# Reordering the two-phase GNN + FFN schedule across the scalar, tensor and vector queues: peeled first pair, reshaped last pairs, earlier message and transpose evacuation, later missed-edge count

A Trainium2 kernel in raw Bass, reviewed for correctness before it was run.

## The reference

~~~python
import numpy as np
import jax
import jax.numpy as jnp
def _softmax(x, axis=-1):
    return jax.nn.softmax(x, axis=axis)
def _gelu(x):
    return jax.nn.gelu(x, approximate=True)
def _silu(x):
    return jax.nn.silu(x)
def _sigmoid(x):
    return jax.nn.sigmoid(x)
def _layernorm(x, axis=-1, eps=1e-05):
    m = jnp.mean(x, axis=axis, keepdims=True)
    v = jnp.var(x, axis=axis, keepdims=True)
    return (x - m) / jnp.sqrt(v + eps)
def _scatter_add(tgt, idx, src, axis=0):
    return tgt.at[idx].add(src)
def _segment_sum(src, seg, n):
    return jax.ops.segment_sum(src, seg, n)
kernel_name = 'mk_gnn_ffn_d1_gnn_r8_e90bd3'
def setup_inputs(seed: int=0):
    np.random.seed(seed)
    _w = jnp.asarray
    def _rec_inputs():
        import jax
        import jax.numpy as jnp
        _gk = jax.random.key(seed)
        x = -8.776e-05 + 1 * jax.random.normal(jax.random.fold_in(_gk, 1), (1250, 512), jnp.float32)
        src = jax.random.randint(jax.random.fold_in(_gk, 2), (20000,), 0, 1250, jnp.int32)
        dst = jax.random.randint(jax.random.fold_in(_gk, 3), (20000,), 0, 1250, jnp.int32)
        _o = jnp.argsort(dst, stable=True)
        src = src[_o]
        dst = dst[_o]
        return (x, src, dst)
    x, src, dst = _rec_inputs()
    def _L0_gnn_setup():
        import jax, jax.numpy as jnp
        import numpy as np
        N_NODES = 1250
        N_EDGES = 20000
        DIM = 512
        LN_EPS = 1e-05
        key = jax.random.key(seed)
        ks = jax.random.split(key, 6)
        scale = 1.0 / np.sqrt(DIM)
        h = jax.random.normal(ks[0], (N_NODES, DIM), dtype=jnp.float32)
        edge_index = jax.random.randint(ks[1], (2, N_EDGES), 0, N_NODES, dtype=jnp.int32)
        W_self = jax.random.normal(ks[2], (DIM, DIM), dtype=jnp.float32) * scale
        b_self = jnp.zeros((DIM,), dtype=jnp.float32)
        W_neigh = jax.random.normal(ks[3], (DIM, DIM), dtype=jnp.float32) * scale
        b_neigh = jnp.zeros((DIM,), dtype=jnp.float32)
        ln_gamma = jnp.ones((DIM,), dtype=jnp.float32)
        ln_beta = jnp.zeros((DIM,), dtype=jnp.float32)
        return {'h': h, 'edge_index': edge_index, 'W_self': W_self, 'b_self': b_self, 'W_neigh': W_neigh, 'b_neigh': b_neigh, 'ln_gamma': ln_gamma, 'ln_beta': ln_beta}
    _L0_gnn_all = _L0_gnn_setup()
    _L0_gnn_in = {k: v for k, v in _L0_gnn_all.items() if k in ('W_self', 'b_self', 'W_neigh', 'b_neigh', 'ln_gamma', 'ln_beta')}
    del _L0_gnn_all
    def _L0_ffn_setup():
        import jax, jax.numpy as jnp
        import numpy as np
        E = 64
        K = 2
        CAP = 512
        H = 512
        FFN = 256
        B, S = (8, 512)
        key = jax.random.key(seed)
        ks = jax.random.split(key, 6)
        hidden_states = jax.random.normal(ks[0], (B, S, H), dtype=jnp.float32)
        router_w = jax.random.normal(ks[1], (E, H), dtype=jnp.float32) * (0.01 / np.sqrt(H))
        w1 = jax.random.normal(ks[2], (FFN, H), dtype=jnp.float32) * (1.0 / np.sqrt(H))
        b1 = jnp.zeros((FFN,), dtype=jnp.float32)
        w2 = jax.random.normal(ks[3], (H, FFN), dtype=jnp.float32) * (1.0 / np.sqrt(FFN))
        b2 = jnp.zeros((H,), dtype=jnp.float32)
        return {'hidden_states': hidden_states, 'router_w': router_w, 'w1': w1, 'b1': b1, 'w2': w2, 'b2': b2}
    _L0_ffn_all = _L0_ffn_setup()
    _L0_ffn_in = {k: v for k, v in _L0_ffn_all.items() if k in ('router_w', 'w1', 'b1', 'w2', 'b2')}
    del _L0_ffn_all
    return {'x': x, 'src': src, 'dst': dst, 'L0_gnn_W_self': _L0_gnn_in['W_self'], 'L0_gnn_b_self': _L0_gnn_in['b_self'], 'L0_gnn_W_neigh': _L0_gnn_in['W_neigh'], 'L0_gnn_b_neigh': _L0_gnn_in['b_neigh'], 'L0_gnn_ln_gamma': _L0_gnn_in['ln_gamma'], 'L0_gnn_ln_beta': _L0_gnn_in['ln_beta'], 'L0_ffn_router_w': _L0_ffn_in['router_w'], 'L0_ffn_w1': _L0_ffn_in['w1'], 'L0_ffn_b1': _L0_ffn_in['b1'], 'L0_ffn_w2': _L0_ffn_in['w2'], 'L0_ffn_b2': _L0_ffn_in['b2']}
def reference(x, src, dst, L0_gnn_W_self, L0_gnn_b_self, L0_gnn_W_neigh, L0_gnn_b_neigh, L0_gnn_ln_gamma, L0_gnn_ln_beta, L0_ffn_router_w, L0_ffn_w1, L0_ffn_b1, L0_ffn_w2, L0_ffn_b2):
    import jax
    import jax.numpy as jnp
    def _L0_gnn_ref(h, edge_index, W_self, b_self, W_neigh, b_neigh, ln_gamma, ln_beta):
        import jax, jax.numpy as jnp
        import numpy as np
        N_NODES = 1250
        N_EDGES = 20000
        DIM = 512
        LN_EPS = 1e-05
        n = h.shape[0]
        src = edge_index[0]
        dst = edge_index[1]
        msg = h[dst] @ W_neigh.T + b_neigh
        neigh = jax.ops.segment_sum(msg, src, num_segments=n)
        deg = jax.ops.segment_sum(jnp.ones(src.shape, h.dtype), src, num_segments=n)
        deg = jnp.maximum(deg, 1.0)
        neigh = neigh / deg[:, None]
        out = jax.nn.relu(h @ W_self.T + b_self + neigh)
        x = h + out
        mean = jnp.mean(x, axis=-1, keepdims=True)
        var = jnp.mean(jnp.square(x - mean), axis=-1, keepdims=True)
        return (x - mean) * jax.lax.rsqrt(var + LN_EPS) * ln_gamma + ln_beta
    def _L0_ffn_ref(hidden_states, router_w, w1, b1, w2, b2):
        import jax, jax.numpy as jnp
        import numpy as np
        E = 64
        K = 2
        CAP = 512
        H = 512
        FFN = 256
        B, S = (8, 512)
        orig_shape = hidden_states.shape
        x = hidden_states.reshape(-1, orig_shape[-1])
        T = x.shape[0]
        N = T * K
        logits = jnp.einsum('th,eh->te', x, router_w)
        probs_full = jax.nn.softmax(logits, axis=-1)
        probs, idx = jax.lax.top_k(probs_full, K)
        flat_e = idx.reshape(-1)
        flat_p = probs.reshape(-1)
        order = jnp.argsort(flat_e, stable=True)
        sorted_e = flat_e[order]
        counts = jnp.zeros((E,), jnp.int32).at[flat_e].add(1)
        offsets = jnp.concatenate([jnp.zeros((1,), jnp.int32), jnp.cumsum(counts)[:-1]])
        pos = jnp.arange(N, dtype=jnp.int32) - offsets[sorted_e]
        keep = pos < CAP
        slot = sorted_e * CAP + jnp.minimum(pos, CAP - 1)
        dest = jnp.where(keep, slot, E * CAP)
        tok = order // K
        buf = jnp.zeros((E * CAP + 1, x.shape[-1]), x.dtype).at[dest].set(x[tok])
        buf = buf[:-1]
        h = jax.nn.gelu(jnp.einsum('nh,fh->nf', buf, w1) + b1, approximate=False)
        y = jnp.einsum('nf,hf->nh', h, w2) + b2
        gate = jnp.where(keep, flat_p[order], 0.0)
        contrib = y[jnp.minimum(slot, E * CAP - 1)] * gate[:, None]
        out = jnp.zeros_like(x).at[tok].add(contrib)
        return out.reshape(orig_shape)
    edge_index = jnp.stack([src, dst])
    x = x + _L0_gnn_ref(_layernorm(x, axis=-1), edge_index, L0_gnn_W_self, L0_gnn_b_self, L0_gnn_W_neigh, L0_gnn_b_neigh, L0_gnn_ln_gamma, L0_gnn_ln_beta)
    x = x + _L0_ffn_ref(_layernorm(x, axis=-1)[None], L0_ffn_router_w, L0_ffn_w1, L0_ffn_b1, L0_ffn_w2, L0_ffn_b2)[0]
    return x
_drawn_inputs = setup_inputs
def setup_inputs(seed=0):
    import zlib
    import numpy as np
    out = dict(_drawn_inputs(seed))
    spreads = {'L0_gnn_b_self': (0.0, 0.1),
     'L0_gnn_b_neigh': (0.0, 0.1),
     'L0_gnn_ln_gamma': (1.0, 0.2),
     'L0_gnn_ln_beta': (0.0, 0.1),
     'L0_ffn_b1': (0.0, 0.8),
     'L0_ffn_b2': (0.0, 2.0)}
    factors = {'L0_ffn_router_w': 8.0, 'L0_ffn_w1': 5.804, 'L0_ffn_w2': 5.23}
    for name, (base, spread) in spreads.items():
        noise = np.random.default_rng([zlib.crc32(name.encode()), seed]).standard_normal(out[name].shape)
        drawn = base * np.exp(spread * noise) if base else spread * noise
        out[name] = jnp.asarray(drawn.astype(out[name].dtype))
    for name, factor in factors.items():
        out[name] = (out[name] * factor).astype(out[name].dtype)
    return out
~~~

## The kernel before

This version passed the check below.

Parts that the change does not touch are left out, as marked.

~~~python
import numpy as np
import concourse.bass as bass
from concourse import mybir
from contextlib import ExitStack
N_NODES, N_EDGES, DIM, FFN, EXPERTS, CAPACITY = 1250, 20000, 512, 256, 64, 512
LN_EPS = 1e-5
ROWS = 125
TILES = N_NODES // ROWS
PAIRS = TILES // 2
KC = DIM // 128
FC = FFN // 128
GROUP = 12
PARTS = 10
PART = N_NODES // PARTS
HOT_ROWS = GROUP * PARTS
PER_TILE = -(-ROWS // GROUP)
GROUPS = TILES * PER_TILE
DUOS = GROUPS // 2
QUADS = -(-GROUPS // 4)
QUAD_COLS = 4 * PART
HOT_SLOTS = 6
STAGE_SLOTS = 4
BEFORE = [0, 0, 1, 2, 1, 2, 1, 2, 2, 1]
AFTER = [0, 2, 2, 2, 2, 2, 2, 2, 2, 0]
HIDDEN_STEPS = [slice(0, 2 * ROWS)] * (PAIRS - 1) + [slice(0, ROWS), slice(ROWS, 2 * ROWS)]
BIAS_ROWS = 24
ALIGN = 8
WINDOW = 256
WCHUNKS = WINDOW // 128
STARTS = N_EDGES // ALIGN - WINDOW // ALIGN + 1
SAMPLES = N_EDGES // ALIGN // ROWS
ECHUNKS = N_EDGES // ROWS
ROUND = 1.5 * 2 ** 23
SRC_PARTS = [(0, 500), (500, 500), (1000, 250)]
SH, SW, SG, SF = 64.0, 256.0, 64.0, 16.0
def gnn_ffn(nc, x, windows, src, dst, w_neigh_t, w_self_t, biases, gamma, beta,
            router_t, w1_t, b1, w2_t, counts, out):
    f32, f16, i32, u32 = mybir.dt.float32, mybir.dt.float16, mybir.dt.int32, mybir.dt.uint32
    ALU, ACT, AX = mybir.AluOpType, mybir.ActivationFunctionType, mybir.AxisListType
# ... lines 40 to 43 left out
    with ExitStack() as ctx:
        def sb(name, shape, dt=f32):
            return ctx.enter_context(nc.sbuf_tensor(name, shape, dt))
        def bank(name):
            return ctx.enter_context(nc.psum_tensor(name, [128, 512], f32))
        def sem(name):
            return ctx.enter_context(nc.semaphore(name))
# ... lines 51 to 203 left out
        def _(sp):
# ... lines 205 to 228 left out
            for m in range(QUADS):
                groups = quad_groups(m)
                sp.wait_ge(counts_staged, m + 1)
                sp.dma_start(counts_dram[groups.start:groups.stop].rearrange("g (p n) -> p g n", p=HOT_ROWS),
                             count_stage[:, m % STAGE_SLOTS, 0:PART * len(groups)].rearrange("p (g n) -> p g n", g=len(groups)))\
                    .then_inc(counts_written[m % STAGE_SLOTS], 16)
                while tile < TILES and (4 * m >= PER_TILE * (tile + 1) or m == QUADS - 1):
                    for n in range(PER_TILE * tile // 4, (PER_TILE * (tile + 1) - 1) // 4 + 1):
                        sp.wait_ge(counts_written[n % STAGE_SLOTS], 16 * (n // STAGE_SLOTS + 1))
# ... lines 238 to 298 left out
        def _(act):
# ... lines 300 to 331 left out
            for t in range(TILES):
# ... lines 333 to 346 left out
                    split_hi(w1_raw[:], w1_hi[:])
                if t == 2:
                    act.wait_ge(wr_in, 16)
                    split_hi(wr_raw[:], wr_hi[:])
                if t == 3:
                    act.wait_ge(w2_in, 16)
                    split_hi(w2_raw[:], w2_hi[:])
            def turned_high(i):
                act.wait_ge(xT_made, i + 1)
                if i >= 2:
                    act.wait_ge(hid_made, i // 2)
                act.activation(xT_hi[:, :, i % 2, :], p_T[:, 0:KC * ROWS].rearrange("p (k n) -> p k n", k=KC),
                               ACT.Copy, scale=SH).then_inc(xT_hi_done, 1)
            def sum_squares(i, mean_sem, of, neg_mean, square, to, done):
                act.wait_ge(mean_sem, i + 1)
                act.activation(square[:, i % 2, :], of, ACT.Square, bias=neg_mean[:, i % 2, :],
                               accum_out=to[:, i % 2, :]).then_inc(done, 1)
            def squares_1(i):
                sum_squares(i, mean1_done, x1[:, i % 2, :], neg_mean1, square1, squares1, squares1_done)
            def squares_2(i):
                sum_squares(i, mean2_done, x_all[:, i, :], neg_mean2, square2, squares2, squares2_done)
            def exponentials(j):
                act.wait_ge(shifted_done, j + 1)
                act.activation(expd[:, :, :], shifted[:, :, :], ACT.Exp).then_inc(exp_done, 1)
            def gelus(n):
                tok = HIDDEN_STEPS[n]
                act.wait_ge(hid_made, n + 1)
                if n >= 1:
                    act.wait_ge(hid_done, n)
                for f in range(FC):
                    ins = act.activation(hid[:, f, tok], p_H[n][:, 2 * ROWS * f + tok.start:2 * ROWS * f + tok.stop],
                                         ACT.Gelu, bias=b1_col[:, f:f + 1], scale=1.0 / (SH * SW))
                ins.then_inc(gelu_done, 1)
            squares_1(0)
            squares_2(0)
            squares_1(1)
            turned_high(0)
            squares_2(1)
            squares_1(2)
            for j in range(PAIRS - 1):
                b = 2 * j
                if j >= 2:
                    turned_high(b)
                squares_2(b + 2)
                turned_high(b + 1)
                squares_1(b + 3)
                exponentials(j)
                if b + 4 < TILES:
                    squares_2(b + 3)
                    if j == 0:
                        turned_high(b + 2)
                        gelus(j)
                    squares_1(b + 4)
                if j >= 1:
                    gelus(j)
            squares_2(TILES - 1)
            turned_high(TILES - 2)
            turned_high(TILES - 1)
            exponentials(PAIRS - 1)
            gelus(PAIRS - 1)
            gelus(PAIRS)
        @block.tensor
        def _(pe):
            def products(bank_ap, pairs_, n_chunks, made, bias_pair=None):
                for k in range(n_chunks):
                    for m, (a, b) in enumerate(pairs_):
                        ins = pe.matmul(bank_ap, a(k), b(k), start=(k == 0 and m == 0),
                                        stop=(k == n_chunks - 1 and m == len(pairs_) - 1 and bias_pair is None))
                if bias_pair is not None:
                    ins = pe.matmul(bank_ap, *bias_pair, start=False, stop=True)
                if made is not None:
                    ins.then_inc(made, 1)
            def turn_h(t):
                pe.wait_ge(h_done, t + 1)
                if t >= 1:
                    pe.wait_ge(hT_lo_done, t)
                for k in range(KC):
                    ins = pe.transpose(p_T[:, ROWS * k:ROWS * (k + 1)], h_all[:, t, 128 * k:128 * (k + 1)],
                                       ident[0:ROWS, 0:ROWS])
                ins.then_inc(hT_made, 1)
            def h_times(t, w_hi, w_lo, n, bank_, made, first_lo=None):
                to = bank_[0:ROWS, :]
                for k in range(KC):
                    if first_lo is not None:
                        pe.wait_ge(w_lo_done, first_lo + k + 1)
                    pe.matmul(to, hT_hi[:, t % 2, k, :], w_hi[:, k, :], start=(k == 0), stop=False)
                    pe.matmul(to, hT_hi[:, t % 2, k, :], w_lo[:, k, :], start=False, stop=False)
                    pe.matmul(to, hT_lo[:, t % 2, k, :], w_hi[:, k, :], start=False, stop=False)
                if first_lo == 0:
                    pe.wait_ge(bias_scales_done, 2)
                    pe.wait_ge(bias_moved, 32)
                pe.matmul(to, sh_rows[:, :], bias[:, n, :], start=False, stop=True).then_inc(made, 1)
            def count(m):
                if m >= 2:
                    pe.wait_ge(counts_staged, m - 1)
                for g in quad_groups(m):
# ... lines 443 to 473 left out
                pe.wait_ge(gen_fix_added, TILES * TILES)
            def part_degrees(b):
                pe.wait_ge(counts_in[b], 16)
                for i in range(TILES):
                    ins = pe.matmul(p_D[0:ROWS, TILES * b + i:TILES * b + i + 1], adj[:, b, ROWS * i:ROWS * (i + 1)],
                                    ones[:, 0:1], start=True, stop=True)
                ins.then_inc(deg_made, 1)
            pe.wait_ge(const_done, 4)
            for k in range(SAMPLES):
                pe.wait_ge(below_done, 1 + k // (SAMPLES // 2))
                ins = pe.matmul(p_R[0:GROUPS, 0:1], below[:, :, k], ones[:, 0:1], start=(k == 0), stop=(k == SAMPLES - 1))
            ins.then_inc(start_counted, 1)
            turn_h(0)
            m = 0
            for t in range(TILES):
                if t >= 4:
                    part_degrees(t - 4)
                pe.wait_ge(hT_lo_done, t + 1)
                if t >= 1:
                    pe.wait_ge(g_lo_done, t)
                h_times(t, wn_hi, wn_lo, 0, p_G, g_made, 0 if t == 0 else None)
                for _ in range(BEFORE[t]):
                    count(m)
                    m += 1
                if t == 0:
                    pe.wait_ge(win_f_done, 1)
                    for n in range(2 * WCHUNKS):
                        kind, c = divmod(n, WCHUNKS)
                        ins = pe.transpose(p_R[:, GROUPS * n:GROUPS * (n + 1)], win[:, kind, 128 * c:128 * (c + 1)],
                                           ident[0:GROUPS, 0:GROUPS])
                    ins.then_inc(edges_turned, 1)
                if t + 1 < TILES:
                    turn_h(t + 1)
                if t >= 1:
                    pe.wait_ge(s_done, t)
                h_times(t, ws_hi, ws_lo, 1, p_S, s_made, KC if t == 0 else None)
                for _ in range(AFTER[t]):
                    count(m)
                    m += 1
                if t == 1:
                    pe.wait_ge(n_valid_done, 1)
                    pe.matmul(p_P[0:1, 0:1], n_valid[:, :], onesf[:, :], start=True, stop=True).then_inc(missed_counted, 1)
            for b in range(TILES - 4, TILES - 1):
                part_degrees(b)
            pe.wait_ge(w_lo_done, 2 * KC + 3)
            pe.wait_ge(bias_scales_done, 2)
            pe.wait_ge(const_done, 10)
            pe.wait_ge(missed_done, 1)
            n_missed = pe.value_load(missed[0:1, 0:1], min_val=0, max_val=N_EDGES)
            with pe.If(n_missed > 0):
                general_counts()
            def neighbours(i):
                src_tile = slice(ROWS * i, ROWS * (i + 1))
                if i == 0:
                    pe.wait_ge(g_lo_done, TILES)
                if i == 1:
                    pe.wait_ge(s_done, TILES)
                if i >= 2:
                    pe.wait_ge(neigh_read, i - 1)
                for b in range(TILES):
                    if i == 0 and b == TILES - 1:
                        pe.wait_ge(counts_in[b], 16)
                    pe.matmul(p_N[i % 2][0:ROWS, :], adj[:, b, src_tile], g_hi[:, b, :], start=(b == 0), stop=False)
                    ins = pe.matmul(p_N[i % 2][0:ROWS, :], adj[:, b, src_tile], g_lo[:, b, :], start=False,
                                    stop=(b == TILES - 1))
                ins.then_inc(neigh_made, 1)
            def turn_xn(i):
                pe.wait_ge(xn_done, i + 1)
                if i >= 1:
                    pe.wait_ge(xT_lo_done, i)
                for k in range(KC):
                    ins = pe.transpose(p_T[:, ROWS * k:ROWS * (k + 1)], xn[:, i % 2, 128 * k:128 * (k + 1)],
                                       ident[0:ROWS, 0:ROWS])
                ins.then_inc(xT_made, 1)
            def route(j):
                pe.wait_ge(xT_lo_done, 2 * j + 2)
                if j >= 1:
                    pe.wait_ge(logits_read, j)
                for u in range(2):
                    products(p_R[0:ROWS, EXPERTS * u:EXPERTS * (u + 1)],
# ... lines 554 to 556 left out
                             logits_made if u == 1 else None)
            def hidden(n):
                tok = HIDDEN_STEPS[n]
                used = slice(tok.start // ROWS, tok.stop // ROWS)
                if n == PAIRS:
                    pe.wait_ge(neigh_read, TILES - 1)
                elif n >= 1:
                    pe.wait_ge(gelu_done, n)
                for f in range(FC):
                    cols = slice(128 * f, 128 * (f + 1))
                    products(p_H[n][:, 2 * ROWS * f + tok.start:2 * ROWS * f + tok.stop],
                             [(lambda k: w1_hi[:, k, cols], lambda k: xT_hi[:, k, used, :]),
                              (lambda k: w1_hi[:, k, cols], lambda k: xT_lo[:, k, used, :]),
                              (lambda k: w1_lo[:, k, cols], lambda k: xT_hi[:, k, used, :])], KC,
                             hid_made if f == FC - 1 else None)
            def positions(j):
                pe.wait_ge(chosen_done, j + 1)
                if j >= 1:
                    pe.wait_ge(sum_done, j)
                    pe.wait_ge(gate_done, j)
                for u in range(2):
                    to = p_P[0:ROWS, EXPERTS * u:EXPERTS * (u + 1)]
                    pe.matmul(to, ones[:, :], chosen_sum[:, :], start=True, stop=False)
                    if u == 1:
                        pe.matmul(to, ones[:, :], chosen[:, 0, :], start=False, stop=False)
                    ins = pe.matmul(to, earlier[:, :], chosen[:, u, :], start=False, stop=True)
                ins.then_inc(pos_made, 1)
            def ffn_out(i):
                u = i % 2
                pe.wait_ge(hid_done, i // 2 + 1 if i < TILES - 1 else PAIRS + 1)
                if i == 1:
                    pe.wait_ge(deg_read, 1)
                if i >= 2:
                    pe.wait_ge(out_done, i - 1)
                tok = slice(ROWS * u, ROWS * (u + 1))
                products(p_Y[u][0:ROWS, :], [(lambda k: hid_hi[:, k, tok], lambda k: w2_hi[:, k, :]),
                                          (lambda k: hid_hi[:, k, tok], lambda k: w2_lo[:, k, :]),
                                          (lambda k: hid_lo[:, k, tok], lambda k: w2_hi[:, k, :])], FC, y_made,
                         (sf_rows[:, :], bias[:, 2, :]))
            neighbours(0)
            part_degrees(TILES - 1)
            neighbours(1)
            neighbours(2)
            for j in range(PAIRS - 1):
                b, c = 2 * j, 2 * (j - 1)
                turn_xn(b)
                neighbours(b + 3)
                turn_xn(b + 1)
                if j == 0:
                    neighbours(b + 4)
                else:
                    positions(j - 1)
                    ffn_out(c)
                route(j)
                if j > 0 and b + 4 < TILES:
                    neighbours(b + 4)
                hidden(j)
                if j >= 1:
                    ffn_out(c + 1)
            turn_xn(TILES - 2)
            ffn_out(TILES - 4)
            turn_xn(TILES - 1)
            positions(PAIRS - 2)
            ffn_out(TILES - 3)
            route(PAIRS - 1)
            hidden(PAIRS - 1)
            hidden(PAIRS)
            ffn_out(TILES - 2)
            positions(PAIRS - 1)
            ffn_out(TILES - 1)
        @block.vector
        def _(dve):
            steps = [0]
            def chain(ins):
                steps[0] += 1
                ins.then_inc(dve_step, 1)
                dve.wait_ge(dve_step, steps[0])
            def ts(o, i, s1, s2, op0, op1=None):
                return dve.tensor_scalar(o, i, s1, s2, op0) if op1 is None else dve.tensor_scalar(o, i, s1, s2, op0, op1)
            def stt(o, i0, s, i1, op0, op1):
                return dve.scalar_tensor_tensor(out=o, in0=i0, scalar=s, in1=i1, op0=op0, op1=op1)
            def statistics(src_ap, st, m, done):
                chain(dve.bn_stats(st, src_ap))
                dve.bn_aggr(m, st).then_inc(done, 1)
            def stats_x(t):
                dve.wait_ge(x_in[t], 16)
                if t >= 2:
                    dve.wait_ge(rstd_done, t - 1)
                    dve.wait_ge(h_done, t - 1)
                statistics(x_all[:, t, :], stats[:, t % 2, :], mv[:, t % 2, :], var_done)
            def norm_x(t):
                dve.wait_ge(var_done, t + 1)
                dve.wait_ge(rstd_done, t + 1)
                ts(h_all[:, t, :], x_all[:, t, :], mv[:, t % 2, 0:1], rstd[:, t % 2, :],
                   ALU.subtract, ALU.mult).then_inc(h_done, 1)
            def split_lo(raw, hi, lo, n):
                dve.wait_ge(w_hi_done, n + 1)
                stt(lo, raw, SW, hi, ALU.mult, ALU.subtract).then_inc(w_lo_done, 1)
            def turned_low_h(t):
                dve.wait_ge(hT_hi_done, t + 1)
                stt(hT_lo[:, t % 2, :, :].rearrange("p k n -> p (k n)"), p_T[:, 0:KC * ROWS], SH,
                    hT_hi[:, t % 2, :, :].rearrange("p k n -> p (k n)"), ALU.mult, ALU.subtract).then_inc(hT_lo_done, 1)
            dve.wait_ge(dst_in, 16)
# ... lines 660 to 676 left out
            split_lo(wn_raw[:, 1, :], wn_hi[:, 1, :], wn_lo[:, 1, :], 1)
            turned_low_h(0)
            for k in range(2, KC):
                split_lo(wn_raw[:, k, :], wn_hi[:, k, :], wn_lo[:, k, :], k)
            stats_x(1)
            def edge_keys():
                dve.wait_ge(edges_turned, 1)
                dve.wait_ge(const_done, 6)
                s_, d_ = [p_R[:, WCHUNKS * GROUPS * kind:WCHUNKS * GROUPS * (kind + 1)].rearrange(
                    "p (c g) -> p g c", c=WCHUNKS) for kind in range(2)]
                chain(ts(tenth, s_, 1.0 / PART, 0.5 - 0.5 / PART, ALU.mult, ALU.subtract))
                stt(first_row, d_, float(PARTS), base_row[:, 0:GROUPS, :], ALU.mult, ALU.subtract)
                chain(ts(tenth, tenth, ROUND, ROUND, ALU.add, ALU.subtract))
                dve.tensor_tensor(key_col[:, 0, :, :], first_row, tenth, ALU.add).then_inc(key_cols_done, 1)
                stt(key_col[:, 1, :, :], tenth, -float(PART), s_, ALU.mult, ALU.add).then_inc(key_cols_done, 1)
                dve.wait_ge(key_cols_done, 2)
                dve.wait_ge(const_done, 7)
            def count_valid():
                ts(valid, first_row, 1.0, None, ALU.is_ge)
                d_ = p_R[:, WCHUNKS * GROUPS:2 * WCHUNKS * GROUPS].rearrange("p (c g) -> p g c", c=WCHUNKS)
                chain(stt(next_row, d_, float(PARTS), base_row[:, 1:GROUPS + 1, :], ALU.mult, ALU.subtract))
                dve.scalar_tensor_tensor(out=next_row, in0=next_row, scalar=1.0, in1=valid, op0=ALU.is_lt,
                                         op1=ALU.mult, accum_out=n_valid[:, :]).then_inc(n_valid_done, 1)
            def one_hots(duo):
                q = duo % HOT_SLOTS
                if duo >= HOT_SLOTS:
                    dve.wait_ge(counts_made, (duo - HOT_SLOTS) // 2 + 1)
                keys = key_col[:, :, 2 * duo:2 * duo + 2, :].rearrange("p k g c -> p k (g c)")
                for hot, n, first, kind in ((hot_row, HOT_ROWS, 1, 0), (hot_col, PART, 0, 1)):
                    ins = dve.tensor_tensor(hot[:, q, :, :], iota4[:, first:first + n, :],
                                            keys[:, kind:kind + 1, :].broadcast_to([128, n, 2 * WCHUNKS]), ALU.is_equal)
                ins.then_inc(hot_done, 1)
            def message_low(t):
                dve.wait_ge(g_hi_done, t + 1)
                stt(g_lo[:, t, :], p_G[0:ROWS, :], SG / (SH * SW), g_hi[:, t, :], ALU.mult, ALU.subtract).then_inc(g_lo_done, 1)
            split_lo(ws_raw[:, 0, :], ws_hi[:, 0, :], ws_lo[:, 0, :], KC)
            norm_x(1)
            for k in range(1, KC):
                split_lo(ws_raw[:, k, :], ws_hi[:, k, :], ws_lo[:, k, :], KC + k)
            edge_keys()
            turned_low_h(1)
            stats_x(2)
            message_low(0)
            one_hots(0)
            norm_x(2)
            for duo in range(1, 4):
                one_hots(duo)
            count_valid()
            stats_x(3)
            duo = 4
            for t in range(1, TILES):
                if t + 2 < TILES:
                    norm_x(t + 2)
                message_low(t)
                if t + 1 < TILES:
                    for n in range(min(2 * BEFORE[t + 1], DUOS - duo)):
                        one_hots(duo)
                        duo += 1
                        if n == 0:
                            turned_low_h(t + 1)
                    if BEFORE[t + 1] == 0:
                        turned_low_h(t + 1)
                if t + 3 < TILES:
                    stats_x(t + 3)
                if t == 1:
                    split_lo(w1_raw[:], w1_hi[:], w1_lo[:], 2 * KC)
                if t == 2:
                    split_lo(wr_raw[:], wr_hi[:], wr_lo[:], 2 * KC + 1)
                    dve.wait_ge(missed_counted, 1)
                    ts(missed[:, :], p_P[0:1, 0:1], -1.0, float(N_EDGES), ALU.mult, ALU.add).then_inc(missed_done, 1)
                if t == 3:
                    split_lo(w2_raw[:], w2_hi[:], w2_lo[:], 2 * KC + 2)
                if t + 1 < TILES:
                    for _ in range(2 * AFTER[t + 1]):
                        one_hots(duo)
                        duo += 1
            assert duo == DUOS
            dve.wait_ge(missed_done, 1)
            dve.wait_ge(s_done, TILES)
            dve.wait_ge(const_done, 10)
            dve.wait_ge(xb_done, TILES)
            def general_counts():
                for t in range(TILES):
                    dve.wait_ge(counts_in[t], 16)
                dve.wait_ge(src_in, 16)
                dve.wait_ge(w_lo_done, 2 * KC + 3)
                dve.tensor_copy(all_src, src_all[:, :]).then_inc(gen_ready, 1)
                ts(all_dst, dst_all[:, :], 1.0, None, ALU.add).then_inc(gen_ready, 1)
                dve.memset(all_deg, 0.0).then_inc(gen_ready, 1)
                dve.wait_ge(gen_ready, 3)
                with dve.Fori(0, ECHUNKS) as c:
                    ts(all_src_hot, iota[0:ROWS, 0:N_NODES], all_src[:, bass.ds(c, 1)], None, ALU.is_equal)\
                        .then_inc(gen_src_hot, 1)
                    dve.wait_ge(gen_deg_made, c + 1)
                    dve.tensor_tensor(all_deg, all_deg, p_R[0:ROWS, 0:TILES], ALU.add).then_inc(gen_deg_added, 1)
                    dve.wait_ge(gen_deg_added, c + 1)
                ts(all_deg, all_deg, 1.0, SG, ALU.max, ALU.mult).then_inc(gen_ready, 1)
                dve.wait_ge(gen_ready, 4)
                dve.reciprocal(all_inv_deg, all_deg).then_inc(gen_ready, 1)
                dve.wait_ge(gen_ready, 5)
                with dve.Fori(0, TILES) as b:
                    dve.memset(all_counts, 0.0).then_inc(gen_zeroed, 1)
                    with dve.Fori(0, ECHUNKS) as c:
                        ts(all_dst_hot, iota[0:ROWS, 1:1 + ROWS], all_dst[:, bass.ds(c, 1)], None, ALU.is_equal)
                        ts(all_src_hot, iota[0:ROWS, 0:N_NODES], all_src[:, bass.ds(c, 1)], None, ALU.is_equal)\
                            .then_inc(gen_hot, 1)
                        dve.wait_ge(gen_zeroed, b + 1)
                        dve.wait_ge(gen_made, b * ECHUNKS + c + 1)
# ... lines 785 to 810 left out
            with dve.If(n_missed > 0):
                dve.tensor_copy(inv_deg[:, :], all_inv_deg).then_inc(gen_ready, 1)
                dve.wait_ge(gen_ready, 6)
            def before_relu(i):
                u = i % 2
                dve.wait_ge(neigh_made, i + 1)
                stt(relu_in[:, u, :], p_N[u][0:ROWS, :], inv_deg[:, i:i + 1], s_all[:, i, :], ALU.mult, ALU.add).then_inc(neigh_read, 1)
            def residual(i):
                u = i % 2
                dve.wait_ge(neigh_read, i + 1)
                dve.scalar_tensor_tensor(out=x1[:, u, :], in0=relu_in[:, u, :], scalar=0.0, in1=h_all[:, i, :],
                                         op0=ALU.max, op1=ALU.add, accum_out=sum1[:, u, :]).then_inc(x1_done, 1)
            def mean_1(i):
                dve.wait_ge(x1_done, i + 1)
                ts(neg_mean1[:, i % 2, :], sum1[:, i % 2, :], -1.0 / DIM, None, ALU.mult).then_inc(mean1_done, 1)
            def centre(i):
                u = i % 2
                dve.wait_ge(mean1_done, i + 1)
                stt(centred[:, u, :], x1[:, u, :], neg_mean1[:, u, :], gam[:, :], ALU.add, ALU.mult).then_inc(centred_done, 1)
            def gnn_out(i):
                u = i % 2
                dve.wait_ge(centred_done, i + 1)
                dve.wait_ge(rstd1_done, i + 1)
                dve.scalar_tensor_tensor(out=x_all[:, i, :], in0=centred[:, u, :], scalar=rstd1[:, u, :],
                                         in1=x_all[:, i, :], op0=ALU.mult, op1=ALU.add,
                                         accum_out=sum2[:, u, :]).then_inc(x2_done, 1)
            def mean_2(i):
                dve.wait_ge(x2_done, i + 1)
                ts(neg_mean2[:, i % 2, :], sum2[:, i % 2, :], -1.0 / DIM, None, ALU.mult).then_inc(mean2_done, 1)
            def norm_2(i):
                u = i % 2
                dve.wait_ge(rstd2_done, i + 1)
                if i >= 2:
                    dve.wait_ge(xT_made, i - 1)
                ts(xn[:, u, :], x_all[:, i, :], neg_mean2[:, u, :], rstd2[:, u, :], ALU.add, ALU.mult).then_inc(xn_done, 1)
            def xT_low(i):
                dve.wait_ge(xT_hi_done, i + 1)
                stt(xT_lo[:, :, i % 2, :], p_T[:, 0:KC * ROWS].rearrange("p (k n) -> p k n", k=KC), SH,
                    xT_hi[:, :, i % 2, :], ALU.mult, ALU.subtract).then_inc(xT_lo_done, 1)
            def wide(ap):
                return ap.unsqueeze(2).broadcast_to([ROWS, 2, EXPERTS])
            def softmax_in(j):
                dve.wait_ge(logits_made, j + 1)
                ts(logits[:, :, :], p_R[0:ROWS, 0:2 * EXPERTS].rearrange("p (u e) -> p u e", u=2),
# ... lines 855 to 857 left out
                dve.tensor_tensor(shifted[:, :, :], logits[:, :, :], wide(top[:, :]), ALU.subtract).then_inc(shifted_done, 1)
            def softmax_out(j):
                dve.wait_ge(exp_done, j + 1)
                chain(dve.tensor_reduce(esum[:, :], expd[:, :, :], AX.X, ALU.add))
                chain(dve.reciprocal(rsum[:, :], esum[:, :]))
                dve.tensor_tensor(probs[:, :, :], expd[:, :, :], wide(rsum[:, :]), ALU.mult).then_inc(probs_done, 1)
            def best_two(j):
                dve.wait_ge(probs_done, j + 1)
                dve.max(best[:, 0, :], probs[:, 0, :])
                chain(dve.max(best[:, 1, :], probs[:, 1, :]))
                dve.max_index(best_at[:, 0, :], best[:, 0, :], probs[:, 0, :])
                dve.max_index(best_at[:, 1, :], best[:, 1, :], probs[:, 1, :]).then_inc(best_done, 1)
            def choose(j):
                dve.wait_ge(best_done, j + 1)
                chain(dve.tensor_copy(best_f[:, :, :], best_at[:, :, :]))
# ... lines 873 to 879 left out
                ins.then_inc(chosen_done, 1)
            def chosen_probs(j):
                dve.wait_ge(chosen_done, j + 1)
                dve.tensor_tensor(chosen_p[:, :, :], probs[:, :, :], chosen[:, :, :], ALU.mult).then_inc(chosen_p_done, 1)
            def gates(j):
                dve.wait_ge(chosen_p_done, j + 1)
                dve.wait_ge(pos_made, j + 1)
                chain(stt(kept_p[:, :, :], p_P[0:ROWS, 0:2 * EXPERTS].rearrange("p (u e) -> p u e", u=2), float(CAPACITY),
                          chosen_p[:, :, :], ALU.is_lt, ALU.mult))
                chain(dve.tensor_reduce(gate[:, :, :], kept_p[:, :, :], AX.X, ALU.add))
                ts(gate_s[:, :, :], gate[:, :, :], 1.0 / (SF * SW), None, ALU.mult).then_inc(gate_done, 1)
                if j < PAIRS - 1:
                    chain(dve.tensor_tensor(chosen_sum[:, :], chosen_sum[:, :], chosen[:, 0, :], ALU.add))
                    dve.tensor_tensor(chosen_sum[:, :], chosen_sum[:, :], chosen[:, 1, :], ALU.add).then_inc(sum_done, 1)
            def hidden_high(n):
                tok = HIDDEN_STEPS[n]
                dve.wait_ge(gelu_done, n + 1)
                if n >= 1:
                    dve.wait_ge(y_made, 2 * n if n < PAIRS - 1 else TILES - 3 + n - (PAIRS - 1))
                ts(hid_hi[:, :, tok], hid[:, :, tok], SF, None, ALU.mult).then_inc(hid_hi_done, 1)
            def hidden_low(n):
                tok = HIDDEN_STEPS[n]
                dve.wait_ge(hid_hi_done, n + 1)
                stt(hid_lo[:, :, tok], hid[:, :, tok], SF, hid_hi[:, :, tok], ALU.mult, ALU.subtract).then_inc(hid_done, 1)
            def result(i):
                u = i % 2
                dve.wait_ge(y_made, i + 1)
                dve.wait_ge(gate_done, i // 2 + 1)
                stt(s_all[:, i, :], p_Y[u][0:ROWS, :], gate_s[:, u, :], x_all[:, i, :], ALU.mult, ALU.add).then_inc(out_done, 1)
            before_relu(0)
            residual(0)
            mean_1(0)
            centre(0)
            gnn_out(0)
            mean_2(0)
            before_relu(1)
            residual(1)
            mean_1(1)
            norm_2(0)
            centre(1)
            gnn_out(1)
            mean_2(1)
            xT_low(0)
            before_relu(2)
            residual(2)
            mean_1(2)
            norm_2(1)
            centre(2)
            for j in range(PAIRS - 1):
                b, c, d = 2 * j, 2 * (j - 1), 2 * (j - 2)
                gnn_out(b + 2)
                if j >= 2:
                    xT_low(b)
                mean_2(b + 2)
                if j >= 2:
                    hidden_high(j - 1)
                    result(d + 1)
                    hidden_low(j - 1)
                norm_2(b + 2)
                before_relu(b + 3)
                xT_low(b + 1)
                residual(b + 3)
                if j >= 1:
                    gates(j - 1)
                mean_1(b + 3)
                if j >= 1:
                    result(c)
                centre(b + 3)
                softmax_in(j)
                gnn_out(b + 3)
                softmax_out(j)
                mean_2(b + 3)
                best_two(j)
                if b + 4 < TILES:
                    choose(j)
                    norm_2(b + 3)
                    chosen_probs(j)
                    if j == 0:
                        xT_low(b + 2)
                    before_relu(b + 4)
                    residual(b + 4)
                    mean_1(b + 4)
                    centre(b + 4)
                    if j == 0:
                        hidden_high(j)
                        hidden_low(j)
            hidden_high(PAIRS - 2)
            hidden_low(PAIRS - 2)
            choose(PAIRS - 2)
            xT_low(TILES - 2)
            norm_2(TILES - 1)
            chosen_probs(PAIRS - 2)
            result(TILES - 5)
            xT_low(TILES - 1)
            gates(PAIRS - 2)
            result(TILES - 4)
            softmax_in(PAIRS - 1)
            result(TILES - 3)
            softmax_out(PAIRS - 1)
            best_two(PAIRS - 1)
            hidden_high(PAIRS - 1)
            hidden_low(PAIRS - 1)
            choose(PAIRS - 1)
            chosen_probs(PAIRS - 1)
            hidden_high(PAIRS)
            hidden_low(PAIRS)
            gates(PAIRS - 1)
            result(TILES - 2)
            result(TILES - 1)
def kernel(**inputs):
    import concourse.bacc as _bacc
    from concourse.bass_utils import run_bass_kernel_spmd as _run
    src = np.ascontiguousarray(inputs["src"])
    dst = np.ascontiguousarray(inputs["dst"])
    span = WINDOW // ALIGN
    windows = np.concatenate([np.reshape(e, (N_EDGES // ALIGN, ALIGN))[k:k + STARTS]
                              for e in (src, dst) for k in range(span)], axis=1)
    arrays_in = [
        ("x", inputs["x"]), ("windows", windows), ("src", src), ("dst", dst),
        ("w_neigh_t", inputs["L0_gnn_W_neigh"].T), ("w_self_t", inputs["L0_gnn_W_self"].T),
        ("biases", np.concatenate([inputs["L0_gnn_b_neigh"], inputs["L0_gnn_b_self"], inputs["L0_ffn_b2"]])),
        ("gamma", inputs["L0_gnn_ln_gamma"]), ("beta", inputs["L0_gnn_ln_beta"]),
        ("router_t", inputs["L0_ffn_router_w"].T), ("w1_t", inputs["L0_ffn_w1"].T), ("b1", np.reshape(inputs["L0_ffn_b1"], (FC, 128)).T),
        ("w2_t", inputs["L0_ffn_w2"].T),
    ]
    nc = _bacc.Bacc("TRN2", target_bir_lowering=False, num_devices=1)
    arrays, args = {}, []
    for name, a in arrays_in:
        a = np.ascontiguousarray(a)
        arrays[f"in_{name}"] = a
        args.append(nc.dram_tensor(f"in_{name}", a.shape, mybir.dt.from_np(a.dtype), kind="ExternalInput").ap())
    args.append(nc.dram_tensor("counts", (GROUPS, GROUP * N_NODES), mybir.dt.float16, kind="Internal").ap())
    args.append(nc.dram_tensor("result", (N_NODES, DIM), mybir.dt.float32, kind="ExternalOutput").ap())
    gnn_ffn(nc, *args)
    r = _run(nc, [arrays], core_ids=[0])
    return r.results[0]["result"]
~~~

## The change

The change retimes a hand-synchronised kernel without altering its arithmetic. It peels the first pair out of the second-phase loops so that its start can be interleaved by hand. It also reshapes the last pairs so that the FFN hidden matmuls and GELU run ahead of routing and softmax. In the first phase, message evacuation and the second transpose move ahead of the edge-key work. The check for missed edges moves one tile later, which should shorten stalls between the tensor, scalar and vector engines.

~~~diff
--- before.py
+++ after.py
@@ -382,25 +382,33 @@
             squares_1(1)
             turned_high(0)
             squares_2(1)
             squares_1(2)
-            for j in range(PAIRS - 1):
+            squares_2(2)
+            turned_high(1)
+            squares_1(3)
+            exponentials(0)
+            squares_2(3)
+            turned_high(2)
+            gelus(0)
+            turned_high(3)
+            squares_1(4)
+            squares_2(4)
+            for j in range(1, PAIRS - 1):
                 b = 2 * j
                 if j >= 2:
                     turned_high(b)
-                squares_2(b + 2)
-                turned_high(b + 1)
+                    squares_2(b + 2)
+                    turned_high(b + 1)
                 squares_1(b + 3)
-                exponentials(j)
                 if b + 4 < TILES:
+                    exponentials(j)
                     squares_2(b + 3)
-                    if j == 0:
-                        turned_high(b + 2)
-                        gelus(j)
                     squares_1(b + 4)
-                if j >= 1:
                     gelus(j)
             squares_2(TILES - 1)
+            gelus(PAIRS - 2)
+            exponentials(PAIRS - 2)
             turned_high(TILES - 2)
             turned_high(TILES - 1)
             exponentials(PAIRS - 1)
             gelus(PAIRS - 1)
@@ -509,9 +517,9 @@
                 h_times(t, ws_hi, ws_lo, 1, p_S, s_made, KC if t == 0 else None)
                 for _ in range(AFTER[t]):
                     count(m)
                     m += 1
-                if t == 1:
+                if t == 2:
                     pe.wait_ge(n_valid_done, 1)
                     pe.matmul(p_P[0:1, 0:1], n_valid[:, :], onesf[:, :], start=True, stop=True).then_inc(missed_counted, 1)
             for b in range(TILES - 4, TILES - 1):
                 part_degrees(b)
@@ -596,29 +604,34 @@
             neighbours(0)
             part_degrees(TILES - 1)
             neighbours(1)
             neighbours(2)
-            for j in range(PAIRS - 1):
+            turn_xn(0)
+            neighbours(3)
+            turn_xn(1)
+            neighbours(4)
+            route(0)
+            hidden(0)
+            for j in range(1, PAIRS - 1):
                 b, c = 2 * j, 2 * (j - 1)
                 turn_xn(b)
                 neighbours(b + 3)
                 turn_xn(b + 1)
-                if j == 0:
+                positions(j - 1)
+                ffn_out(c)
+                if b + 4 < TILES:
+                    route(j)
                     neighbours(b + 4)
+                    hidden(j)
                 else:
-                    positions(j - 1)
-                    ffn_out(c)
-                route(j)
-                if j > 0 and b + 4 < TILES:
-                    neighbours(b + 4)
-                hidden(j)
-                if j >= 1:
-                    ffn_out(c + 1)
+                    hidden(j)
+                    route(j)
+                ffn_out(c + 1)
             turn_xn(TILES - 2)
             ffn_out(TILES - 4)
             turn_xn(TILES - 1)
+            ffn_out(TILES - 3)
             positions(PAIRS - 2)
-            ffn_out(TILES - 3)
             route(PAIRS - 1)
             hidden(PAIRS - 1)
             hidden(PAIRS)
             ffn_out(TILES - 2)
@@ -712,28 +725,31 @@
             split_lo(ws_raw[:, 0, :], ws_hi[:, 0, :], ws_lo[:, 0, :], KC)
             norm_x(1)
             for k in range(1, KC):
                 split_lo(ws_raw[:, k, :], ws_hi[:, k, :], ws_lo[:, k, :], KC + k)
+            message_low(0)
+            turned_low_h(1)
             edge_keys()
-            turned_low_h(1)
             stats_x(2)
-            message_low(0)
             one_hots(0)
             norm_x(2)
             for duo in range(1, 4):
                 one_hots(duo)
-            count_valid()
             stats_x(3)
             duo = 4
             for t in range(1, TILES):
+                message_low(t)
+                if t == 1:
+                    turned_low_h(t + 1)
                 if t + 2 < TILES:
                     norm_x(t + 2)
-                message_low(t)
+                if t == 1:
+                    count_valid()
                 if t + 1 < TILES:
                     for n in range(min(2 * BEFORE[t + 1], DUOS - duo)):
                         one_hots(duo)
                         duo += 1
-                        if n == 0:
+                        if n == 0 and t > 1:
                             turned_low_h(t + 1)
                     if BEFORE[t + 1] == 0:
                         turned_low_h(t + 1)
                 if t + 3 < TILES:
@@ -741,8 +757,9 @@
                 if t == 1:
                     split_lo(w1_raw[:], w1_hi[:], w1_lo[:], 2 * KC)
                 if t == 2:
                     split_lo(wr_raw[:], wr_hi[:], wr_lo[:], 2 * KC + 1)
+                if t == 3:
                     dve.wait_ge(missed_counted, 1)
                     ts(missed[:, :], p_P[0:1, 0:1], -1.0, float(N_EDGES), ALU.mult, ALU.add).then_inc(missed_done, 1)
                 if t == 3:
                     split_lo(w2_raw[:], w2_hi[:], w2_lo[:], 2 * KC + 2)
@@ -924,9 +941,33 @@
             residual(2)
             mean_1(2)
             norm_2(1)
             centre(2)
-            for j in range(PAIRS - 1):
+            gnn_out(2)
+            mean_2(2)
+            norm_2(2)
+            before_relu(3)
+            xT_low(1)
+            residual(3)
+            mean_1(3)
+            centre(3)
+            softmax_in(0)
+            gnn_out(3)
+            softmax_out(0)
+            mean_2(3)
+            best_two(0)
+            choose(0)
+            norm_2(3)
+            chosen_probs(0)
+            xT_low(2)
+            before_relu(4)
+            hidden_high(0)
+            residual(4)
+            hidden_low(0)
+            mean_1(4)
+            centre(4)
+            xT_low(3)
+            for j in range(1, PAIRS - 1):
                 b, c, d = 2 * j, 2 * (j - 1), 2 * (j - 2)
                 gnn_out(b + 2)
                 if j >= 2:
                     xT_low(b)
@@ -936,42 +977,41 @@
                     result(d + 1)
                     hidden_low(j - 1)
                 norm_2(b + 2)
                 before_relu(b + 3)
-                xT_low(b + 1)
+                if j >= 2:
+                    xT_low(b + 1)
                 residual(b + 3)
-                if j >= 1:
-                    gates(j - 1)
+                gates(j - 1)
                 mean_1(b + 3)
-                if j >= 1:
-                    result(c)
+                result(c)
                 centre(b + 3)
-                softmax_in(j)
-                gnn_out(b + 3)
-                softmax_out(j)
-                mean_2(b + 3)
-                best_two(j)
                 if b + 4 < TILES:
+                    softmax_in(j)
+                    gnn_out(b + 3)
+                    softmax_out(j)
+                    mean_2(b + 3)
+                    best_two(j)
                     choose(j)
                     norm_2(b + 3)
                     chosen_probs(j)
-                    if j == 0:
-                        xT_low(b + 2)
                     before_relu(b + 4)
                     residual(b + 4)
                     mean_1(b + 4)
                     centre(b + 4)
-                    if j == 0:
-                        hidden_high(j)
-                        hidden_low(j)
+            gnn_out(TILES - 1)
+            mean_2(TILES - 1)
             hidden_high(PAIRS - 2)
             hidden_low(PAIRS - 2)
+            softmax_in(PAIRS - 2)
+            norm_2(TILES - 1)
+            softmax_out(PAIRS - 2)
+            result(TILES - 5)
+            best_two(PAIRS - 2)
+            xT_low(TILES - 2)
             choose(PAIRS - 2)
-            xT_low(TILES - 2)
-            norm_2(TILES - 1)
+            xT_low(TILES - 1)
             chosen_probs(PAIRS - 2)
-            result(TILES - 5)
-            xT_low(TILES - 1)
             gates(PAIRS - 2)
             result(TILES - 4)
             softmax_in(PAIRS - 1)
             result(TILES - 3)
~~~

## The check

The check is the build for the chip, then a run in the instruction-level simulator with its race detector on. The run must end, and the outputs must be finite and agree with the reference within bounds. The ways it can end:

A. it passes
B. a data race: two accesses to the same memory (SBUF, PSUM or DRAM) that nothing orders, a PSUM bank conflict among them
C. a semaphore race: a wait that different increments can meet, or an increment or clear that is not ordered with a wait and can change what the wait sees
D. deadlock or hang: instructions wait on each other for ever, whether the build finds the cycle, the simulator stops, or the run times out
E. NaN or inf turns up in an output or on the way
F. wrong values: finite, but they differ from the reference by more than the check allows
G. a read of memory that was never written or still holds another tile's data, or an access out of bounds
H. the build refuses the kernel: no space, an operand or instruction that the hardware rules do not allow, or a check of the builder such as low-precision accumulation
I. the chip stops the program with an error

## The review, before the run

All ordering here is by hand-placed semaphores, so each moved call must keep the waits it relied on, including waits supplied by a neighbouring call.

**First phase.**
- `message_low(0)` needs `g_made` 1. That needs `w_lo_done` 4 plus the bias waits, all independent of `edge_keys`.
- `turned_low_h(1)` needs `turn_h(1)`, whose `h_done` 2 comes from `norm_x(1)`, already issued.
- At t=1, `turned_low_h(2)` needs `turn_h(3-1)`, which waits `h_done` 3 and `hT_lo_done` 2. Both are met.
- `count_valid` now runs at vector t=1 and the tensor wait on `n_valid_done` sits at t=2. The tensor engine's `count(2)` before it needs duos 4 and 5, issued right after `count_valid`.
- `one_hots(6)` and `one_hots(8)` need `counts_made` 1 and 2, which come from tensor t=1.
- `missed_counted` is raised at tensor t=2 and awaited at vector t=3, so there is no cycle.
- `count_valid` reads `p_R` later than before. The first counts were already unordered against it in the passing version, so the count banks cannot be `p_R`. The aliases of `valid` and `next_row` are not shown.

**Second phase, deadlock.** The three queues were walked in step.
- Peeled pair: `hidden_high(0)` needs `gelus(0)`, which needs `hidden(0)`, which needs only `neighbours(4)` and `route(0)`. `xT_low(3)` needs `turned_high(3)`, after `gelus(0)`; `turn_xn(3)` needs `xT_lo_done` 3.
- Tail: `hidden_high(3)` needs `gelu_done` 4 and `y_made` 6. `ffn_out(5)` follows `route(3)`, whose `xT_lo_done` 8 is already met.
- `positions(3)` after `ffn_out(7)` needs `out_done` 6 from `result(5)`, issued earlier.
- No cycle was found, and increment totals are unchanged.

**Reuse.**
- `turned_high(8)` overwrites slot 0 of `xT_hi`. Its `hid_made` 4 no longer implies `route(3)` is done, but `xT_made` 9 does, because `turn_xn(8)` follows `route(3)`. The Trainium skill's TensorE page says matmuls complete in program order.
- `gate_s`: `result(5)` precedes `gates(3)`.
- `shifted`: `softmax_out(3)` has waited `exp_done` 4 before `softmax_in(4)`.
- `chosen`: `gates(2)` waits `pos_made` 3 before `choose(3)`.

**Least trusted place: the j=3 trip on the tensor queue.** The `else` branch now issues `hidden(j)` before `route(j)`. `hidden(3)` reads `xT_hi[:, k, used, :]` and `xT_lo[:, k, used, :]` with `used` = 0:2, which are tiles 6 and 7. Its only wait is `pe.wait_ge(gelu_done, n)`, that is 3. The wait that covered these operands is in `route`: `pe.wait_ge(xT_lo_done, 2 * j + 2)`, that is 8. It now comes afterwards.

The earlier tensor waits on that trip do not replace it:
- `turn_xn(7)` waits `xT_lo_done` 7, which covers tile 6 only. It cannot cover the evacuation of the transpose it is about to make.
- `positions(2)` waits `chosen_done` 3, `sum_done` 2 and `gate_done` 2, all from the vector engine's j=2 trip or earlier.
- `ffn_out(4)` waits `hid_done` 3 and `out_done` 3. `hidden_low(2)` raises `hid_done` to 3 before `norm_2(8)`, `before_relu(9)` and `xT_low(7)`.
- `gelu_done` 3 comes from `gelus(2)`, before `turned_high(6)` on the scalar queue.

So nothing orders the scalar engine's write of `xT_hi[:, :, 1, :]` in `turned_high(7)`, or the vector engine's write of `xT_lo[:, :, 1, :]` in `xT_low(7)`, before the matmuls of `hidden(3)`. Only the few matmuls of `positions(2)` and `ffn_out(4)` stand between. The slots hold tile 5, which is finite, so no NaN marks the fault. An ordering-based detector should report it, and an unlucky timing would also give wrong FFN rows for tile 7. Every other pair still has `route` before `hidden`.

Shapes, dtypes, bank sizes and arithmetic are unchanged.

Chances: A 6%, B 86%, C 2%, D 3%, E 0.5%, F 1.5%, G 0.5%, H 0.3%, I 0.2%.

Forecast: B.

## The result

The version failed with a data race.

~~~text
RaceCondition: Single-core race (core 0)
WRITE(xT) without proper synchronization with prior op READ(xT) which is PE instruction #1074, but this WRITE is only synchronized with PE instructions through #1059.
Prior Instruction I-2123 :  PE Matmult out=[dt.float32@p_A0_set:[[512, 128], [1, 250]]] in=[dt.float16@xT_set:[[2000, 128], [1, 250]], dt.float16@w1_lo_set:[[1024, 128], [1, 128]]] start_tensor_calc=False stop_tensor_calc=False tile_size=(128, 128) tile_position=(0, 0) 
Current Instruction I-621 : ACT Activation wait:S[hid_made]>=3 out=[dt.float16@xT_set+125:[[2000, 128], [250, 4], [1, 125]]] in=[dt.float32@p_T_set:[[512, 128], [1, 500]], 0, 64, 0] func=ActivationFunctionType.Copy  update:S[xT_hi_done]++1
~~~

## The repair

A later version passed the same check. Against the failing version:

~~~diff
--- before.py
+++ after.py
@@ -349,18 +349,19 @@
                     act.wait_ge(wr_in, 16)
                     split_hi(wr_raw[:], wr_hi[:])
                 if t == 3:
                     act.wait_ge(w2_in, 16)
                     split_hi(w2_raw[:], w2_hi[:])
             def turned_high(i):
                 act.wait_ge(xT_made, i + 1)
                 if i >= 2:
                     act.wait_ge(hid_made, i // 2)
+                    act.wait_ge(logits_made, i // 2)
                 act.activation(xT_hi[:, :, i % 2, :], p_T[:, 0:KC * ROWS].rearrange("p (k n) -> p k n", k=KC),
                                ACT.Copy, scale=SH).then_inc(xT_hi_done, 1)
             def sum_squares(i, mean_sem, of, neg_mean, square, to, done):
                 act.wait_ge(mean_sem, i + 1)
                 act.activation(square[:, i % 2, :], of, ACT.Square, bias=neg_mean[:, i % 2, :],
                                accum_out=to[:, i % 2, :]).then_inc(done, 1)
             def squares_1(i):
                 sum_squares(i, mean1_done, x1[:, i % 2, :], neg_mean1, square1, squares1, squares1_done)
             def squares_2(i):
@@ -560,18 +561,19 @@
                 for u in range(2):
                     products(p_R[0:ROWS, EXPERTS * u:EXPERTS * (u + 1)],
                              [(lambda k: xT_hi[:, k, u, :], lambda k: wr_hi[:, k, :]),
                               (lambda k: xT_hi[:, k, u, :], lambda k: wr_lo[:, k, :]),
                               (lambda k: xT_lo[:, k, u, :], lambda k: wr_hi[:, k, :])], KC,
                              logits_made if u == 1 else None)
             def hidden(n):
                 tok = HIDDEN_STEPS[n]
                 used = slice(tok.start // ROWS, tok.stop // ROWS)
+                pe.wait_ge(xT_lo_done, min(2 * n + 2, TILES))
                 if n == PAIRS:
                     pe.wait_ge(neigh_read, TILES - 1)
                 elif n >= 1:
                     pe.wait_ge(gelu_done, n)
                 for f in range(FC):
                     cols = slice(128 * f, 128 * (f + 1))
                     products(p_H[n][:, 2 * ROWS * f + tok.start:2 * ROWS * f + tok.stop],
                              [(lambda k: w1_hi[:, k, cols], lambda k: xT_hi[:, k, used, :]),
                               (lambda k: w1_hi[:, k, cols], lambda k: xT_lo[:, k, used, :]),
~~~

## Which parts matter

Each of these was run through the same check:

- only the part of the repair at lines 358 to 358 (from `act.activation(xT_hi[:, :, i % 2, :], p_T[:, 0:KC * ROWS].rearrange("p`) of the failing version: failed with a data race, as before
- only the part of the repair at lines 569 to 569 (from `if n == PAIRS:`) of the failing version: passed the check

## Why

The fault is the new branch order on the tensor queue:

~~~text
else:
    hidden(j)
    route(j)
~~~

In the loop `for j in range(1, PAIRS - 1)`, `PAIRS` is 5, so j runs 1 to 3. The branch is taken only when `b + 4 < TILES` is false, which is j = 3. In the passing version `route(j)` came first on every trip, and its `pe.wait_ge(xT_lo_done, 2 * j + 2)` also protected `hidden(j)`, which had no operand wait of its own. At j = 3 the value 8 is now awaited only after `hidden(3)`. The one wait inside `hidden(3)` is `pe.wait_ge(gelu_done, n)`, with value 3, and it says nothing about tile 7.

The message matches this pair.
- The write waits `S[hid_made]>=3` and lands at `xT_set+125`. In `turned_high`, `i // 2` is 3 for i = 6 or 7, and the odd slot selects i = 7.
- The read takes `w1_lo` and 250 columns of `xT`, all at offset 0, with neither start nor stop set. That is the third product of k = 0, f = 0 in `hidden`.
- `hid_made` at 3 already covers `hidden(0)` to `hidden(2)`, so the read belongs to `hidden(3)`.
- The instruction numbers agree if only matmuls and transposes are counted. After the last transpose of `turn_xn(7)`, `positions(2)` issues 5 matmuls, `ffn_out(4)` issues 7, and the named product is the third of `hidden(3)`. Then 1059 + 5 + 7 + 3 = 1074.

So `turned_high(7)` is ordered after `turn_xn(7)` through `xT_made`, but not with the matmuls of `hidden(3)`. The tool lists the read as the prior operation: in that run it was taken before tile 7 was written, while slot 1 still held tile 5. The intended order is write, then read. Making the write wait for this read would be the wrong cure.

The repair line that matters is `pe.wait_ge(xT_lo_done, min(2 * n + 2, TILES))` in `hidden`. For n = 3 it waits for 8. `xT_low(7)` raises that value after waiting for `xT_hi_done` 8, so one wait covers both the high and low halves. The run with this part alone passed. It cures the fault, since it restores the dependence that `route` used to supply. For n = 4 and n = 5 it waits for 10, which `route(4)` has already awaited. For n = 0 to 2 `route(n)` also precedes.

`act.wait_ge(logits_made, i // 2)` in `turned_high` alone failed with a data race, as before, and the check passes without it. It guards `route`'s reads against overwriting. `act.wait_ge(xT_made, i + 1)` already covers these, because for i of 2 or more `turn_xn(i)` follows `route(i // 2 - 1)` on the tensor queue.

The runs do not show the output values the failing version would have produced, nor a report on `xT_lo`, which the code leaves exposed in the same way. They also do not show why the tool named the third product when the first reads the same bytes.

## On a chip

It would be a real hazard on a chip: the Trainium skill's architecture page says engines run in parallel and synchronise only through semaphores, and no semaphore makes `hidden(3)` wait for tile 7 to be written into `xT_hi` and `xT_lo`. If the matmuls came first, they would use tile 5's values for tile 7's rows and give finite, wrong FFN results; nothing was run on a chip, so how often that timing occurs is not shown.

## The review in hindsight

The review was right, and it named the failing pair: `turned_high(7)` against the matmuls of `hidden(3)`. The deciding step was the sentence "The wait that covered these operands is in `route`: `pe.wait_ge(xT_lo_done, 2 * j + 2)`, that is 8. It now comes afterwards." It then worked through other tensor waits on that trip (`xT_lo_done` 7 in `turn_xn(7)`, those of `positions(2)` and `ffn_out(4)`, and `gelu_done` 3) and showed with numbers that none of them implied tile 7's writes. It did not list `turn_xn(6)`, `neighbours(9)` or the `xn_done` 8 wait of `turn_xn(7)`, which do not imply them either.

It also cleared the overwrite of slot 0 by `turned_high(8)`, on the ground that `turn_xn(8)` follows `route(3)`. The partial runs agree: the `logits_made` wait was not needed to pass.

One remark, correct as a condition, can now be sharpened. It left wrong rows to "an unlucky timing", whereas the tool lists the read as the earlier operation, so the simulated run already had the bad order.

## What to carry to other kernels

When two calls on one queue swap places, list the waits inside the one that used to come first and check which operands of the other they protected. A helper that reads a buffer without waiting for its producer relies on waits placed by the calls around it; putting the wait into the helper removes that reliance for that buffer, and a move still has to be checked for its other operands, for buffer reuse and for deadlock. When a detector reports a write against an earlier read, decide from the data flow which should come first: here the reader lacked the wait, and the repair's wait in the writer (`logits_made`, which concerns `route`'s reads) left the race when tried alone.
